# A change to a kernel

A Trainium2 kernel in raw Bass. Each change is traced through the code before it is run; then its result is given, and at the end why.

## The inputs

The reference program's inputs, by name, type and shape:

~~~text
x: float32 [2, 1024, 256]
ctx_1024: float32 [2, 77, 256]
L0_attn_g1: float32 [256]
L0_attn_Wq: float32 [1024, 256]
L0_attn_Wkv: float32 [128, 256]
L0_attn_Wout: float32 [256, 1024]
L0_attn_g2: float32 [256]
L0_xattn_W_q: float32 [256, 256]
L0_xattn_b_q: float32 [256]
L0_xattn_W_k: float32 [256, 256]
L0_xattn_b_k: float32 [256]
L0_xattn_W_v: float32 [256, 256]
L0_xattn_b_v: float32 [256]
L0_xattn_W_out: float32 [256, 256]
L0_xattn_b_out: float32 [256]
L0_ffn_w_router: float32 [256, 4]
L0_ffn_w_v: float32 [4, 256, 2048]
L0_ffn_w_proj: float32 [4, 1024, 256]
~~~

## The kernel

This version passes the check below. Parts that the changes do not touch are left out, as marked.

~~~python
from contextlib import ExitStack
import concourse.bass as bass
from concourse import mybir
F32 = mybir.dt.float32
F32R = mybir.dt.float32r
I32 = mybir.dt.int32
ACT = mybir.ActivationFunctionType
ALU = mybir.AluOpType
AX = mybir.AxisListType
P = 128
BATCH, SEQ, DIM = 2, 1024, 256
TOKENS = BATCH * SEQ
TILES = TOKENS // P
TPB = SEQ // P
CH = DIM // P
HEADS, DH = 16, 64
GROUPS = 4
HPG = HEADS // GROUPS
QKV = HEADS * DH + 2 * DH
NQ = 3
QB = QKV // NQ
CTX, CPAD = 77, 80
XH, XD = 16, 16
HK = XH * CPAD
HKC = HK // P
HALF = HKC // CH
SB = 4 * CTX
EXP, HID = 4, 1024
SORTED = TOKENS // P + EXP - 1
ROW = DIM + 1
EPS = 1e-5
SIM_SCALE = 16.0
RING = 4
KV = TPB + 2
XS = 4
WB = 3
STAGES = [
# ... lines 38 to 44 left out
    ("q_turn", 2, 1, 0.47), ("scores", 2, -2, 0.50), ("q_turn", 3, 1, 0.51), ("heads_out", 1, 0, 0.51),
    ("scores", 3, -2, 0.54), ("q_turn", 4, 1, 0.55), ("x1_stats", 0, -1, 0.56), ("qkv", 0, 2, 0.58),
    ("xattn_out", 0, -3, 0.61), ("qkv", 1, 2, 0.62), ("probs_exp", 0, -2, 0.64), ("qkv", 2, 2, 0.66),
    ("z2_norm", 0, -1, 0.68), ("probs_sum", 0, -2, 0.69), ("qkv_squares", 0, 2, 0.72),
    ("x2_logits", 0, -3, 0.74), ("heads_out", 2, 0, 0.76), ("qkv_sums", 0, 2, 0.78),
]
READER = {
    "z_turn": ["act"], "qkv": ["act"] * 3, "q_turn": ["act"] * 5,
    "heads_out": ["dve"] * 4, "out_turn": ["act"] * 2, "out_proj": ["dve"], "z2_turn": ["act"],
    "xq": ["act"], "scores": ["dve"] * 4, "probs_turn": ["act"] * 3, "probs_v": ["dve"], "xo_turn": ["act"],
    "xattn_out": ["dve"], "v_turn": ["act"] * 3,
}
LN = 4
AHEAD = 3
LATER = {"pe": 0, "dve": 2, "act": 3, "pool": 3}
AT_THE_END = {"xattn_out": 0.61, "x2_logits": 0.74}
UNITS = 2 * EXP * CH
EARLY = [("weights_high", 0, TILES, 6), ("weights_high", 1, TILES, 6), ("weights_low", 0, TILES, 7),
# ... lines 63 to 66 left out
EARLY_UNITS = 8
RAW = 4
IDLE_POSITIONS = 8
MIN_POSITIONS = 8
FIRST_SLOT, LAST_SLOT = -2, TILES - 1 + 3
def plan_steps():
    steps, start = [], []
    for t in range(TILES):
        for g in range(GROUPS):
            start.append(len(steps))
            steps += [(t, g, j) for j in range(t % TPB + 1)]
    start.append(len(steps))
    return steps, start
def plan_side(start, freed):
    positions, side = [], []
    counts = {e: sum(1 for q, _ in freed if q == e) for e in ("act", "dve")}
    def fill(name, part):
        if name not in READER:
            return None
        e = READER[name][part]
        counts[e] += 1
        freed.append((e, counts[e]))
        return len(freed) - 1
    for slot in range(FIRST_SLOT, LAST_SLOT + 1):
        if 0 <= slot < TILES:
            own = range(start[GROUPS * slot], start[GROUPS * (slot + 1)])
            ks = []
            most = len(own) - AHEAD
            for n, k in enumerate(own[:most]):
                ks += [k] + [None] * (max(most, MIN_POSITIONS - AHEAD) * (n + 1) // most - len(ks) - 1)
            ks += own[most:]
        else:
            ks = [None] * IDLE_POSITIONS
        here = [[] for _ in ks]
        placed = []
        for name, part, shift, at in STAGES:
            n = int(at * len(ks))
            if name == "heads_out" and shift == 0 and 0 <= slot < TILES:
                n = max(n, ks.index(start[GROUPS * slot + part + 1] - 1) + 1)
            if slot > TILES and name in AT_THE_END:
                at = AT_THE_END[name]
                n = int(at * len(ks))
            placed.append((n, at, name, part, slot + shift))
        for n, at, name, part, t in sorted(placed):
            if not 0 <= t < TILES:
                continue
            here[n].append((name, part, t))
        for name, n, its_slot, at in EARLY:
            if slot == its_slot:
                here[at].append((name, n, TILES))
        if slot < 0:
            b = slot - FIRST_SLOT
            for n in range(3):
                here[2 + n].append(("v_turn", n, b))
            if b == BATCH - 1:
                ks += [None] * max(LATER.values())
                here += [[] for _ in range(max(LATER.values()))]
        positions += ks
        side += [[(name, part, t, fill(name, part)) for name, part, t in stages] for stages in here]
    return positions, side
def build(nc, x, wqkv_t, wout_t, g1, g2, ctx_t, xwq_t, xwk_t, xwv_t, xwout_t, biases, xbout,
          wr_t, w_v, w_proj, out):
    steps, group_start = plan_steps()
    N_STEPS = len(steps)
    freed = [("dve", m + 1) for m in range(2 * CH)]
    positions, side = plan_side(group_start, freed)
    group_end = {group_start[n + 1] - 1: n for n in range(len(group_start) - 1)}
    job_of = {(name, part, t): job for here in side for name, part, t, job in here}
    N_SIDE = len(freed)
    x_rows = x.rearrange("(t p) d -> p t d", p=P)
    with ExitStack() as keep:
        def sem(name):
            return keep.enter_context(nc.semaphore(name))
        def sb(ctx, name, shape, dt=F32):
            return ctx.enter_context(nc.sbuf_tensor(name, shape, dt))
# ... lines 142 to 148 left out
        xall = sb(keep, "xall", [P, TILES, ROW])
        ident = sb(keep, "ident", [P, P])
        half = sb(keep, "half", [P, HEADS + 2])
# ... lines 152 to 172 left out
        wk = sb(early, "wk", [P, CH, DIM])
        wv = sb(early, "wv", [P, CH, DIM])
        ctxs = sb(early, "ctxs", [P, CH, BATCH * CTX])
        kvT = sb(early, "kvT", [P, 4, BATCH, CPAD])
# ... lines 177 to 183 left out
        on = [sb(early, f"on{n}", [P, HEADS * DH]) for n in range(2)]
# ... lines 185 to 204 left out
        bcol = sb(early, "bcol", [P, 3, CH])
# ... lines 206 to 209 left out
        g1c = sb(early, "g1c", [P, CH])
        g2b = sb(early, "g2b", [P, DIM])
        boutb = sb(early, "boutb", [P, DIM])
        wrb = sb(early, "wrb", [P, EXP, DIM])
        stat = sb(early, "stat", [P, TILES, 6])
        mv = sb(early, "mv", [P, TILES, 2])
        rin = sb(early, "rin", [P, TILES])
        rstd = sb(early, "rstd", [P, TILES])
# ... lines 218 to 248 left out
        late.close()
        S = [keep.enter_context(nc.psum_tensor(f"S{n}", [P, 512], F32)) for n in range(AHEAD)]
        O = [keep.enter_context(nc.psum_tensor(f"O{n}", [P, 512], F32)) for n in range(2)]
        W = [keep.enter_context(nc.psum_tensor(f"W{n}", [P, 512], F32)) for n in range(WB)]
        HT = [W[2], S[2]]
        sorted_rows = nc.dram_tensor("sorted_rows", [SORTED * P, ROW], F32, kind="Internal").ap()
        x_in = [sem(f"x_in{b}") for b in range(BATCH)]
        w_in = sem("w_in")
        wk_in = sem("wk_in")
        wo_in = sem("wo_in")
        rows_in = sem("rows_in")
        consts = sem("consts")
        spread = sem("spread")
        dconst = sem("dconst")
        wq_scaled = sem("wq_scaled")
        side_ready = sem("side_ready")
        act_freed = sem("act_freed")
        dve_freed = sem("dve_freed")
        own_ok = sem("own_ok")
        bd_ready = sem("bd_ready")
        xq_ready = sem("xq_ready")
        xo_ready = sem("xo_ready")
        stats_ok = sem("stats_ok")
        stats_in = sem("stats_in")
        rstd_ok = sem("rstd_ok")
# ... lines 274 to 335 left out
        block = keep.enter_context(nc.Block())
        def freed_wait(eng, job):
            if job >= WB:
                who, n = freed[job - WB]
                eng.wait_ge(act_freed if who == "act" else dve_freed, n)
        def store(pool, n):
            pool.wait_ge(res_ready, n + 1)
            pool.indirect_dma_start(out=out, out_offset=bass.IndirectOffsetOnAxis(
                ap=xs[:, n % XS, DIM:ROW].bitcast(I32), axis=0), in_=res[:, n % 2, :], in_offset=None,
                bounds_check=TOKENS - 1, oob_is_err=False).then_inc(stored[n % 2], 16)
        def program(engine):
            for n in range(len(positions) + LATER[engine]):
                k = positions[n] if n < len(positions) else None
                m = n - LATER[engine]
                yield k, side[m] if m >= 0 else []
        def freed_count(name, part, t):
            return freed[job_of[name, part, t]][1]
        def job_count(name, part, t):
            return job_of[name, part, t] + 1
        @block.sync
        def _(sp):
            def load_x(b):
                sp.dma_start(xall[:, b * TPB:(b + 1) * TPB, 0:DIM], x_rows[:, b * TPB:(b + 1) * TPB, :])\
                    .then_inc(x_in[b], 16)
            load_x(0)
            sp.dma_start(wk[:], xwk_t.rearrange("(c p) n -> p c n", p=P)).then_inc(wk_in, 16)
            sp.dma_start(wv[:], xwv_t.rearrange("(c p) n -> p c n", p=P)).then_inc(wk_in, 16)
            sp.dma_start(ctxs[:], ctx_t.rearrange("(c p) n -> p c n", p=P)).then_inc(wk_in, 16)
            sp.dma_start(bcol[:], biases).then_inc(wk_in, 16)
            sp.dma_start(wq2[:], xwq_t.rearrange("(c p) n -> p c n", p=P)).then_inc(wk_in, 16)
            sp.dma_start(wo2[:], xwout_t.rearrange("(c p) n -> p c n", p=P)).then_inc(wk_in, 16)
            load_x(1)
            sp.dma_start(wout[:], wout_t.rearrange("(c p) n -> p c n", p=P)).then_inc(wo_in, 16)
            sp.wait_ge(consts, 11)
            for n in range(SORTED):
                sp.dma_start(sorted_rows[n * P:(n + 1) * P, :], pad_row[:]).then_inc(pad_out, 16)
            sp.wait_ge(pv_done, N_STEPS)
            sp.wait_ge(v_ready, 2 * TILES)
            for n in range(UNITS):
                e, c, a = n // (2 * CH), n // 2 % CH, n % 2
                if n >= RAW:
                    sp.wait_ge(wlo_ready, n - RAW + 1)
                sp.dma_start(raw[:, n % RAW, :], w_v[e, c * P:(c + 1) * P, a * HID:(a + 1) * HID])\
                    .then_inc(raw_in[n % RAW], 16)
                if RAW <= n + 1 < RAW + EXP:
                    e = n + 1 - RAW
                    sp.dma_start(wps[:, e], w_proj[e].rearrange("(c p) n -> p c n", p=P)).then_inc(ffn_w, 16)
            sp.wait_ge(scattered, 16 * TILES)
            for n in range(SORTED):
                if n >= XS:
                    sp.wait_ge(stored[(n - XS) % 2], 16 * ((n - XS) // 2 + 1))
                sp.dma_start(xs[:, n % XS, :], sorted_rows[n * P:(n + 1) * P, :]).then_inc(xs_in[n % XS], 16)
        @block.gpsimd
        def _(pool):
            nc.gpsimd.memset(ident[:], 0.0).then_inc(consts, 1)
            nc.gpsimd.memset(tri[:], 1.0).then_inc(consts, 1)
            nc.gpsimd.memset(own[:], 1.0).then_inc(consts, 1)
            nc.gpsimd.memset(half[:], -0.5).then_inc(consts, 1)
            nc.gpsimd.memset(ones[:], 1.0).then_inc(consts, 1)
            nc.gpsimd.memset(pad_row[:], 0.0).then_inc(consts, 1)
            nc.gpsimd.memset(g2b[0:1, 0:1], 0.0).then_inc(consts, 1)
            pool.wait_ge(consts, 7)
            nc.gpsimd.affine_select(out=ident[:], in_=ident[:], compare_op=ALU.not_equal, fill=1.0, base=0,
                                    pattern=[[-1, P]], channel_multiplier=1).then_inc(consts, 1)
            nc.gpsimd.affine_select(out=tri[:], in_=tri[:], compare_op=ALU.is_gt, fill=0.0, base=0,
                                    pattern=[[1, P]], channel_multiplier=-1).then_inc(consts, 1)
            nc.gpsimd.affine_select(out=own[:], in_=own[:], compare_op=ALU.is_ge, fill=0.0, base=0,
                                    pattern=[[-XD, 8], [0, CPAD]], channel_multiplier=1).then_inc(own_ok, 1)
            pool.wait_ge(own_ok, 1)
            nc.gpsimd.affine_select(out=own[:], in_=own[:], compare_op=ALU.is_ge, fill=0.0, base=XD - 1,
                                    pattern=[[XD, 8], [0, CPAD]], channel_multiplier=-1).then_inc(own_ok, 1)
            nc.gpsimd.iota(xall[:, :, DIM:ROW].bitcast(I32), pattern=[[P, TILES], [0, 1]], base=0,
                           channel_multiplier=1).then_inc(consts, 1)
            nc.gpsimd.iota(pad_row[:, DIM:ROW].bitcast(I32), pattern=[[0, 1]], base=TOKENS,
                           channel_multiplier=0).then_inc(consts, 1)
            pool.dma_start(g2b[0:1, :], g2.rearrange("(a n) -> a n", a=1)).then_inc(rows_in, 16)
            pool.dma_start(boutb[0:1, :], xbout.rearrange("(a n) -> a n", a=1)).then_inc(rows_in, 16)
            pool.dma_start(wrb[0:1, :, :], wr_t.rearrange("(a e) n -> a e n", a=1)).then_inc(rows_in, 16)
            pool.wait_ge(consts, 11)
            for b in range(BATCH):
                pool.wait_ge(stats_in, b + 1)
                here = slice(b * TPB, (b + 1) * TPB)
                nc.gpsimd.tensor_tensor(rstd[:, here], rin[:, here], half[:, 0:TPB], ALU.pow).then_inc(rstd_ok, 1)
            pool.wait_ge(rows_in, 48)
            nc.gpsimd.partition_broadcast(g2b[:], g2b[0:1, :]).then_inc(spread, 1)
            nc.gpsimd.partition_broadcast(boutb[:], boutb[0:1, :]).then_inc(spread, 1)
            nc.gpsimd.partition_broadcast(wrb[:].rearrange("p e n -> p (e n)"),
                                          wrb[0:1].rearrange("p e n -> p (e n)")).then_inc(spread, 1)
            n_root = 0
            def root():
                nonlocal n_root
                n_root += 1
                pool.wait_ge(ln_step, n_root)
                nc.gpsimd.tensor_tensor(rs2[:, n_root % LN, :], ri2[:, n_root % LN, :], half[:, 0:1], ALU.pow).then_inc(ln_root, 1)
            for k, stages in program("pool"):
                if k is not None and steps[k][2] == steps[k][0] % TPB:
                    pool.wait_ge(p_ready, k + 1)
                    blk = pr[:, k % RING, :].rearrange("p (h q) -> p h q", h=HPG)
                    nc.gpsimd.affine_select(out=blk, in_=blk, compare_op=ALU.is_ge, fill=0.0, base=0,
                                            pattern=[[0, HPG], [1, P]], channel_multiplier=-1).then_inc(masked, 1)
                for name, part, t, job in stages:
                    if name == "qkv_sums":
                        pool.wait_ge(ssc_ready, t + 1)
                        if t >= 1:
                            pool.wait_ge(qn_ready, t)
                        nc.gpsimd.tensor_tensor(rn[:, 0:HEADS + 1], ssc[:, 0:HEADS + 1], half[:, 0:HEADS + 1],
                                                ALU.pow).then_inc(rn_ready, 1)
                    elif name == "q_low":
                        pool.wait_ge(qhi_ready, t + 1)
                        pool.wait_ge(qlo_ready, t + 1)
                        if t >= KV:
                            pool.wait_ge(pv_done, group_start[GROUPS * TPB * ((t - KV) // TPB + 1)])
                        vs = t % KV
                        nc.gpsimd.tensor_copy(vhi[:, vs, 0:DH], qhl[:, HEADS + 1, 0, :].bitcast(F32)).then_inc(v_ready, 1)
                        nc.gpsimd.tensor_copy(vlo[:, vs, 0:DH], qhl[:, HEADS + 1, 1, :].bitcast(F32)).then_inc(v_ready, 1)
                    elif name == "out_proj":
                        root()
                    elif name == "xa_norm":
                        pool.wait_ge(xa_ready, t + 1)
                        nc.gpsimd.tensor_tensor(xa[:], xa[:], g2b[:], ALU.mult).then_inc(xa_step, 1)
                        pool.wait_ge(xa_step, t + 1)
                        nc.gpsimd.tensor_tensor(xall[:, t, 0:DIM], xall[:, t, 0:DIM], xa[:], ALU.add)\
                            .then_inc(x1_ready, 1)
                    elif name == "x1_stats":
                        root()
# ... lines 461 to 468 left out
            pool.wait_ge(logit_ready, TILES)
            nc.gpsimd.iota(tnum_i[:], pattern=[[1, SORTED + 1]], base=0, channel_multiplier=0).then_inc(tile_num, 1)
            pool.wait_ge(pos_ready, 1)
            for t in range(TILES):
                pool.indirect_dma_start(out=sorted_rows, out_offset=bass.IndirectOffsetOnAxis(ap=pos_i[:, t:t + 1], axis=0),
                                        in_=xall[:, t, :], in_offset=None).then_inc(scattered, 16)
            for n in range(SORTED):
                pool.wait_ge(f_step, n + 1)
                nc.gpsimd.tensor_tensor(frs[:], fri[:], half[:, 0:1], ALU.pow).then_inc(f_root, 1)
                if n >= 2:
                    store(pool, n - 2)
# ... lines 480 to 484 left out
        def _(act):
            def carry_off(G_):
                act.wait_ge(pv_done, group_start[G_ + 1])
                if G_ >= 2:
                    act.wait_ge(rl_ready, G_ - 1)
                nc.scalar.copy(oT[0:DH + 1, G_ % 2, :], O[G_ % 2][0:DH + 1, :]).then_inc(ot_ready, 1)
            def weights_high(n):
                act.wait_ge(raw_in[n % RAW], 16 * (n // RAW + 1))
                nc.scalar.copy(whl[:, n, 0, :], raw[:, n % RAW, :]).then_inc(whi_ready, 1)
            act.dma_start(wqkv[:], wqkv_t.rearrange("(c p) n -> p c n", p=P)).then_inc(w_in, 16)
            act.dma_start(g1c[:], g1).then_inc(w_in, 16)
            for n, (k, stages) in enumerate(program("act")):
                if k is not None:
                    act.wait_ge(s_ready, k + 1)
                    if k >= RING:
                        act.wait_ge(pl_ready, k - RING + 1)
                    nc.scalar.activation(pr[:, k % RING, :], S[k % AHEAD][:], ACT.Exp, scale=SIM_SCALE)\
# ... lines 502 to 504 left out
                for name, part, t, job in stages:
                    if name == "z_turn":
                        act.wait_ge(side_ready, job + 1)
                        if t >= 1:
                            act.wait_ge(side_ready, job_count("qkv", 2, t - 1))
                        nc.scalar.copy(zT[:].rearrange("p c n -> p (c n)"), W[job % WB][:, 0:DIM]).then_inc(act_freed, 1)
                    elif name == "qkv":
# ... lines 512 to 516 left out
                    elif name == "qkv_squares":
                        act.wait_ge(act_freed, freed_count("qkv", 2, t))
                        if t >= 1:
                            act.wait_ge(ss_ready, t)
# ... lines 521 to 590 left out
            def rows_high(n):
                act.wait_ge(f_turn, n + 1)
                if n >= 1:
                    act.wait_ge(up_ready, 2 * n)
                nc.scalar.copy(fzh[:].rearrange("p c n -> p (c n)"), W[0][:, 0:DIM]).then_inc(fzh_ready, 1)
            def hidden_out(n):
                for c in range(2):
                    act.wait_ge(h_turned, 2 * n + c + 1)
                    if n >= 1 and c == 0:
                        act.wait_ge(down_ready, n)
                    nc.scalar.copy(hT[:, 4 * c:4 * c + 4, :].rearrange("p c q -> p (c q)"), HT[c][:]).then_inc(hT_ready, 1)
# ... lines 602 to 614 left out
        def _(dve):
# ... lines 616 to 618 left out
            def own_step(ins):
                nonlocal n_self
                n_self += 1
                ins.then_inc(ln_self, 1)
                dve.wait_ge(ln_self, n_self)
            def root_of(src):
                nonlocal n_ln
                n_ln += 1
                n = n_ln % LN
                own_step(nc.vector.bn_stats(st2[:], src))
                own_step(nc.vector.bn_aggr(mv2[:, n, :], st2[:]))
                if n_ln > LN:
                    dve.wait_ge(ln_root, n_ln - LN)
                nc.vector.tensor_scalar(ri2[:, n, :], mv2[:, n, 1:2], EPS, None, ALU.add).then_inc(ln_step, 1)
            def normed(out_, src):
                nonlocal n_used
                n_used += 1
                dve.wait_ge(ln_root, n_used)
                return nc.vector.tensor_scalar(out_, src, mv2[:, n_used % LN, 0:1], rs2[:, n_used % LN, :],
                                               ALU.subtract, ALU.mult)
            def weights_low(n):
                dve.wait_ge(whi_ready, n + 1)
                nc.vector.tensor_tensor(whl[:, n, 1, :], raw[:, n % RAW, :], whl[:, n, 0, :].bitcast(F32),
                                        ALU.subtract).then_inc(wlo_ready, 1)
            nc.vector.memset(floor[:, 0:HEADS], 3.90625e-27).then_inc(dconst, 1)
            nc.vector.memset(floor[:, HEADS:HEADS + 2], 1e-24).then_inc(dconst, 1)
            nc.vector.memset(rn[:], 1.0).then_inc(dconst, 1)
            nc.vector.memset(kvT[:], 0.0).then_inc(dconst, 1)
            nc.vector.memset(sc[:, :, CTX:CPAD], 0.0).then_inc(dconst, 1)
            dve.wait_ge(dconst, 5)
            def statistics(b):
                dve.wait_ge(x_in[b], 16)
                for t in range(b * TPB, (b + 1) * TPB):
                    nc.vector.bn_stats(stat[:, t, :], xall[:, t, 0:DIM]).then_inc(stats_ok, 1)
                for t in range(b * TPB, (b + 1) * TPB):
                    dve.wait_ge(stats_ok, t + b * TPB + 1)
                    nc.vector.bn_aggr(mv[:, t, :], stat[:, t, :]).then_inc(stats_ok, 1)
                dve.wait_ge(stats_ok, 2 * TPB * (b + 1))
                here = slice(b * TPB, (b + 1) * TPB)
                nc.vector.tensor_scalar(rin[:, here], mv[:, here, 1], 1.0 + EPS, EPS * EPS, ALU.mult, ALU.add)\
                    .then_inc(stats_in, 1)
            statistics(0)
            dve.wait_ge(wk_in, 16 * 6)
            for m in range(4):
                dve.wait_ge(side_ready, m + 1)
                src = W[m % WB][:, 0:BATCH * CTX].rearrange("p (b k) -> p b k", b=BATCH)
                nc.vector.tensor_scalar(kvT[:, m, :, 0:CTX], src, bcol[:, 1 + m // CH, m % CH:m % CH + 1],
                                        0.25 if m < CH else 1.0, ALU.add, ALU.mult).then_inc(dve_freed, 1)
            dve.wait_ge(dve_freed, 4)
            dve.wait_ge(own_ok, 2)
            dve.wait_ge(consts, 11)
            def blocks(b):
                for m in range(CH):
                    for dst, src in ((kbd, m), (vbd, CH + m)):
                        nc.vector.tensor_tensor(dst[:, b, m], own[:], kvT[:, src, b, :].unsqueeze(1).broadcast_to([P, 8, CPAD]),
                                                ALU.mult).then_inc(bd_ready, 1)
            blocks(0)
            nc.vector.memset(vhi[:, :, DH:DH + 2].bitcast(F32), 1.0).then_inc(dconst, 1)
            nc.vector.memset(vlo[:, :, DH:DH + 2].bitcast(F32), 0.0).then_inc(dconst, 1)
            dve.wait_ge(w_in, 32)
            for c in range(CH):
                nc.vector.tensor_scalar(wqkv[:, c, :], wqkv[:, c, :], g1c[:, c:c + 1], None, ALU.mult).then_inc(wq_scaled, 1)
            blocks(1)
            statistics(1)
            diag = 0
            for k, stages in program("dve"):
                if k is not None:
                    t, _, j = steps[k]
                    if j == t % TPB:
                        diag += 1
# ... lines 689 to 692 left out
                        dve.wait_ge(pv_done, k - RING + 1)
                    nc.vector.tensor_copy(ph[:, k % RING, :], pr[:, k % RING, :]).then_inc(ph_ready, 1)
                    dve.wait_ge(ph_ready, k + 1)
                    nc.vector.tensor_tensor(pl[:, k % RING, :], pr[:, k % RING, :], ph[:, k % RING, :].bitcast(F32),
                                            ALU.subtract).then_inc(pl_ready, 1)
                for name, part, t, job in stages:
                    if name == "norm_x":
                        if t % TPB == 0:
                            dve.wait_ge(rstd_ok, t // TPB + 1)
                        if t >= 2:
                            dve.wait_ge(side_ready, job_count("z_turn", 0, t - 2))
                        nc.vector.tensor_scalar(z[t % 2][:], xall[:, t, 0:DIM], mv[:, t, 0:1], rstd[:, t:t + 1],
                                                ALU.subtract, ALU.mult).then_inc(z_ready, 1)
                    elif name == "qkv_sums":
                        dve.wait_ge(sq_ready, t + 1)
# ... lines 708 to 712 left out
                        if t >= 1:
                            dve.wait_ge(rn_ready, t)
                        nc.vector.tensor_tensor(ssc[:], ss[:], floor[:], ALU.max).then_inc(ssc_ready, 1)
                    elif name == "q_norm":
                        dve.wait_ge(rn_ready, t + 1)
# ... lines 718 to 780 left out
                    elif name == "probs_v":
# ... lines 782 to 785 left out
                        nc.vector.tensor_tensor(xo[:].rearrange("p (h d) -> p h d", d=XD),
                                                W[job % WB][:, 0:DIM].rearrange("p (h d) -> p h d", d=XD),
                                                rsm[:].unsqueeze(2).broadcast_to([P, XH, XD]), ALU.mult)\
                            .then_inc(dve_freed, 1)
                    elif name == "xattn_out":
                        dve.wait_ge(side_ready, job + 1)
                        dve.wait_ge(x1b_ready, t + 1)
                        nc.vector.tensor_tensor(xall[:, t, 0:DIM], xall[:, t, 0:DIM], W[job % WB][:, 0:DIM], ALU.add)\
                            .then_inc(dve_freed, 1)
                        dve.wait_ge(dve_freed, freed[job][1])
                        dve.sem_inc(x2_ready, 1)
                        root_of(xall[:, t, 0:DIM])
                    elif name == "weights_low":
                        weights_low(part)
                    elif name == "x2_logits":
                        dve.wait_ge(spread, 3)
                        normed(z3[:], xall[:, t, 0:DIM]).then_inc(z3_ready, 1)
                        dve.wait_ge(z3_ready, t + 1)
                        for e in range(EXP):
                            last = nc.vector.tensor_tensor_reduce(junk[:], z3[:], wrb[:, e, :], 1.0, 0.0, ALU.mult, ALU.add,
                                                                  logits[:, t, e:e + 1])
                            own_step(last)
                        dve.sem_inc(logit_ready, 1)
            n_r = 0
            def r(ins):
                nonlocal n_r
                n_r += 1
                ins.then_inc(route, 1)
                dve.wait_ge(route, n_r)
# ... lines 815 to 858 left out
            def f(ins):
                nonlocal n_f
                n_f += 1
                ins.then_inc(f_self, 1)
                dve.wait_ge(f_self, n_f)
            for n in range(EARLY_UNITS, UNITS):
                weights_low(n)
            def norm_rows(n):
                src = xs[:, n % XS, 0:DIM]
                dve.wait_ge(xs_in[n % XS], 16 * (n // XS + 1))
                f(nc.vector.bn_stats(fst[:], src))
                f(nc.vector.bn_aggr(fmv[:], fst[:]))
                nc.vector.tensor_scalar(fri[:], fmv[:, 1:2], EPS, None, ALU.add).then_inc(f_step, 1)
                dve.wait_ge(f_root, n + 1)
                if n >= 1:
                    dve.wait_ge(f_turn, n)
                nc.vector.tensor_scalar(fz[:], src, fmv[:, 0:1], frs[:], ALU.subtract, ALU.mult).then_inc(fz_ready, 1)
            def rows_low(n):
                dve.wait_ge(fzh_ready, n + 1)
                nc.vector.tensor_tensor(fzl[:].rearrange("p c n -> p (c n)"), W[0][:, 0:DIM],
                                        fzh[:].rearrange("p c n -> p (c n)").bitcast(F32), ALU.subtract)\
                    .then_inc(fzT_ready, 1)
            def add_rows(n):
                dve.wait_ge(down_ready, n + 1)
                if n >= 2:
                    dve.wait_ge(stored[n % 2], 16 * (n // 2))
                nc.vector.tensor_tensor(res[:, n % 2, :], xs[:, n % XS, 0:DIM], W[1][:, 0:DIM], ALU.add)\
                    .then_inc(res_ready, 1)
            norm_rows(0)
            rows_low(0)
            for n in range(SORTED):
                if n + 1 < SORTED:
                    norm_rows(n + 1)
                for c in range(2):
                    dve.wait_ge(gate_ready, 2 * n + c + 1)
                    dve.wait_ge(up_ready, 2 * n + 2)
                    nc.vector.tensor_tensor(gate[:, n % 2, c * 512:(c + 1) * 512], gate[:, n % 2, c * 512:(c + 1) * 512],
                                            O[c][:], ALU.mult).then_inc(h_ready, 1)
                if n + 1 < SORTED:
                    rows_low(n + 1)
                if n >= 1:
                    add_rows(n - 1)
            add_rows(SORTED - 1)
        @block.tensor
        def _(pe):
            pe.wait_ge(wk_in, 16 * 6)
            pe.wait_ge(consts, 11)
            for m in range(2 * CH):
                freed_wait(pe, m)
                wt = wk if m < CH else wv
                for c in range(CH):
                    mm = nc.tensor.matmul(W[m % WB][:, 0:BATCH * CTX], wt[:, c, (m % CH) * P:(m % CH + 1) * P], ctxs[:, c, :],
                                          start=c == 0, stop=c == CH - 1)
                mm.then_inc(side_ready, 1)
            def scores_of(k):
                t, g, j = steps[k]
                if k >= AHEAD:
                    pe.wait_ge(p_ready, k - AHEAD + 1)
                if g == 0 and j == 0:
                    pe.wait_ge(act_freed, freed_count("q_turn", 4, t))
                ks = (t - t % TPB + j) % KV
                q = qT[t % 2][:, HPG * g:HPG * (g + 1), :].rearrange("p h q -> p (h q)")
                nc.tensor.matmul(S[k % AHEAD][:], kT[:, ks, 0, :], q, start=True, stop=False)
                nc.tensor.matmul(S[k % AHEAD][:], kT[:, ks, 1, :], q, start=False, stop=True).then_inc(s_ready, 1)
            def values_of(k):
                t, g, j = steps[k]
                G_ = GROUPS * t + g
# ... lines 926 to 937 left out
                pe.wait_ge(pl_ready, k + 1)
                nc.tensor.matmul(o, vhi[:, vs, 0:DH + 1], pl[:, k % RING, :], start=False, stop=last).then_inc(pv_done, 1)
            for k, stages in program("pe"):
                if k == 0:
                    for n in range(AHEAD):
                        scores_of(n)
                if k is not None:
                    values_of(k)
                    if k + AHEAD < N_STEPS:
                        scores_of(k + AHEAD)
                for name, part, t, job in stages:
                    b = t // TPB
                    if name == "v_turn":
                        pe.wait_ge(bd_ready, 2 * CH * (t + 1))
                        freed_wait(pe, job)
                        for c in range(4 * part, min(4 * part + 4, HKC)):
                            mm = nc.tensor.transpose(W[job % WB][:, (c - 4 * part) * P:(c - 4 * part + 1) * P],
                                                     vbd[:, t, c // HALF].rearrange("p h k -> p (h k)")[:, c % HALF * P:(c % HALF + 1) * P],
                                                     ident[:])
                        mm.then_inc(side_ready, 1)
                    elif name == "z_turn":
                        pe.wait_ge(z_ready, t + 1)
                        freed_wait(pe, job)
                        for c in range(CH):
                            mm = nc.tensor.transpose(W[job % WB][:, c * P:(c + 1) * P], z[t % 2][:, c * P:(c + 1) * P], ident[:])
                        mm.then_inc(side_ready, 1)
                    elif name == "qkv":
                        pe.wait_ge(wq_scaled, CH)
                        pe.wait_ge(act_freed, freed_count("z_turn", 0, t))
                        freed_wait(pe, job)
                        for c in range(CH):
                            mm = nc.tensor.matmul(W[job % WB][:, 0:QB], zT[:, c, :], wqkv[:, c, part * QB:(part + 1) * QB],
# ... lines 970 to 988 left out
                    elif name == "out_turn":
                        pe.wait_ge(dve_freed, freed_count("heads_out", 3, t))
                        freed_wait(pe, job)
                        for c in range(4):
                            mm = nc.tensor.transpose(W[job % WB][:, c * P:(c + 1) * P],
                                                     on[t % 2][:, (4 * part + c) * P:(4 * part + c + 1) * P], ident[:])
                        mm.then_inc(side_ready, 1)
                    elif name == "out_proj":
                        pe.wait_ge(wo_in, 16)
                        pe.wait_ge(act_freed, freed_count("out_turn", 1, t))
                        freed_wait(pe, job)
                        for c in range(8):
                            mm = nc.tensor.matmul(W[job % WB][:, 0:DIM], onT[:, c, :], wout[:, c, :], start=c == 0, stop=c == 7)
                        mm.then_inc(side_ready, 1)
                    elif name == "z2_turn":
                        pe.wait_ge(z2_ready, t + 1)
                        freed_wait(pe, job)
                        for c in range(CH):
                            mm = nc.tensor.transpose(W[job % WB][:, c * P:(c + 1) * P], z2[:, c * P:(c + 1) * P], ident[:])
                        mm.then_inc(side_ready, 1)
                    elif name == "xq":
                        pe.wait_ge(act_freed, freed_count("z2_turn", 0, t))
                        freed_wait(pe, job)
                        for m in range(CH):
                            for c in range(CH):
                                mm = nc.tensor.matmul(W[job % WB][:, m * P:(m + 1) * P], wq2[:, c, m * P:(m + 1) * P], z2T[:, c, :],
                                                      start=c == 0, stop=c == CH - 1)
                        mm.then_inc(side_ready, 1)
                    elif name == "scores":
                        pe.wait_ge(bd_ready, 2 * CH * (b + 1))
                        pe.wait_ge(xq_ready, t + 1)
                        pe.wait_ge(act_freed, freed_count("xq", 0, t))
                        freed_wait(pe, job)
                        nc.tensor.matmul(W[job % WB][:, 0:SB], qx[:, part // 2, :],
                                         kbd[:, b, part // 2, 4 * (part % 2):4 * (part % 2) + 4, 0:CTX],
                                         start=True, stop=True).then_inc(side_ready, 1)
                    elif name == "probs_turn":
                        pe.wait_ge(pe_ready, t + 1)
                        pn = sc[:].rearrange("p h k -> p (h k)")
                        freed_wait(pe, job)
                        for c in range(4 * part, min(4 * part + 4, HKC)):
                            mm = nc.tensor.transpose(W[job % WB][:, (c - 4 * part) * P:(c - 4 * part + 1) * P],
# ... lines 1031 to 1064 left out
            def turn_rows(n):
                pe.wait_ge(fz_ready, n + 1)
                if n >= 1:
                    pe.wait_ge(fzT_ready, n)
                for c in range(CH):
                    mm = nc.tensor.transpose(W[0][:, c * P:(c + 1) * P], fz[:, c * P:(c + 1) * P], ident[:])
                mm.then_inc(f_turn, 1)
# ... lines 1072 to 1086 left out
            def turn_hidden(n):
                pe.wait_ge(h_ready, 2 * n + 2)
                for q in range(2):
                    if n >= 1:
                        pe.wait_ge(hT_ready, 2 * (n - 1) + q + 1)
                    for c in range(4):
                        mm = nc.tensor.transpose(HT[q][:, c * P:(c + 1) * P],
                                                 gate[:, n % 2, (4 * q + c) * P:(4 * q + c + 1) * P], ident[:])
                    mm.then_inc(h_turned, 1)
            def down(n, expert):
                if n >= 1:
                    pe.wait_ge(res_ready, n)
                flat = wps[:].rearrange("p e c n -> p (e c n)")
                for c in range(HID // P):
                    if c % 4 == 0:
                        pe.wait_ge(hT_ready, 2 * n + c // 4 + 1)
                    at = expert * (HID // P * DIM) + c * DIM
                    mm = nc.tensor.matmul(W[1][:, 0:DIM], hT[:, c, :], flat[:, bass.ds(at, DIM)],
                                          start=c == 0, stop=c == HID // P - 1)
                mm.then_inc(down_ready, 1)
# ... lines 1107 to 1118 left out
ONEHOT_STEPS = 10
ROUTE_STEPS = 34
def kernel(**inputs):
# ... lines 1122 to 1145 left out
    for name, a in arrays.items():
        a = np.ascontiguousarray(a)
        feed[f"in_{name}"] = a
        args[name] = nc.dram_tensor(f"in_{name}", a.shape, mybir.dt.from_np(a.dtype), kind="ExternalInput").ap()
    out = nc.dram_tensor("out_0", (TOKENS, DIM), F32, kind="ExternalOutput").ap()
# ... lines 1151 to 1154 left out
~~~

## The check

Each version is built for the chip and then run in the instruction-level simulator with its race detector on. The run must end, and the outputs must be finite and agree with the reference within bounds. A version can fail by a data race, a semaphore race, a deadlock, NaN or inf, wrong values, a read of memory that it has not written, or a refusal by the build. The simulator fills memory that was never written with NaN and refuses most reads of bytes that still belong to an earlier tile. The race detector takes semaphore waits and drains, with what follows from them, as order. Queue order serves between TensorE's matmuls and transposes, except in the row-tile case below; on another engine it does not order a compute instruction's write after an earlier compute instruction's read, whatever the distance. It also counts as data races, when nothing orders them, two engines on one PSUM bank and 32-partition quadrant, reads included; two matmuls from different row tiles of one tiling mode into one bank and quadrant; and two Pool instructions in which different Q7 cores both read or both write the same 16 partitions, the cores being counted from each operand's start partition. A wait on an engine's compute instruction covers its earlier compute instructions. Most reads of SBUF or PSUM bytes last written under another tensor's name are refused, padding included.

## Change 1, to the kernel above

~~~diff
--- before.py
+++ after.py
@@ -48,8 +48,12 @@
     ("z2_norm", 0, -1, 0.68), ("probs_sum", 0, -2, 0.69), ("qkv_squares", 0, 2, 0.72),
     ("x2_logits", 0, -3, 0.74), ("heads_out", 2, 0, 0.76), ("qkv_sums", 0, 2, 0.78),
 ]
+X_PARTS = [(0, 2), (2, TPB), (TPB, TILES)]
+ONCE = [("kv", 0, -2, 6, 0), ("kv", 1, -2, 6, 0), ("kv", 2, -2, 7, 0), ("kv", 3, -2, 7, 0),
+        ("stats", 1, -2, 7, 0), ("blocks", 0, -1, 7, 0), ("stats", 2, 3, 3, 0), ("blocks", 0, 4, 3, 1)]
+ONCE += [("v_turn", n, slot, 5 + n, b) for b, slot in ((0, 0), (1, 5)) for n in range(3)]
 READER = {
-    "z_turn": ["act"], "qkv": ["act"] * 3, "q_turn": ["act"] * 5,
+    "kv": ["dve"] * 4, "z_turn": ["act"], "qkv": ["act"] * 3, "q_turn": ["act"] * 5,
     "heads_out": ["dve"] * 4, "out_turn": ["act"] * 2, "out_proj": ["dve"], "z2_turn": ["act"],
     "xq": ["act"], "scores": ["dve"] * 4, "probs_turn": ["act"] * 3, "probs_v": ["dve"], "xo_turn": ["act"],
     "xattn_out": ["dve"], "v_turn": ["act"] * 3,
@@ -114,13 +118,12 @@
         for name, n, its_slot, at in EARLY:
             if slot == its_slot:
                 here[at].append((name, n, TILES))
-        if slot < 0:
-            b = slot - FIRST_SLOT
-            for n in range(3):
-                here[2 + n].append(("v_turn", n, b))
-            if b == BATCH - 1:
-                ks += [None] * max(LATER.values())
-                here += [[] for _ in range(max(LATER.values()))]
+        for name, n, its_slot, at, b in ONCE:
+            if slot == its_slot:
+                here[at].append((name, n, b))
+        if slot == -1:
+            ks += [None] * max(LATER.values())
+            here += [[] for _ in range(max(LATER.values()))]
         positions += ks
         side += [[(name, part, t, fill(name, part)) for name, part, t in stages] for stages in here]
     return positions, side
@@ -128,7 +131,7 @@
           wr_t, w_v, w_proj, out):
     steps, group_start = plan_steps()
     N_STEPS = len(steps)
-    freed = [("dve", m + 1) for m in range(2 * CH)]
+    freed = []
     positions, side = plan_side(group_start, freed)
     group_end = {group_start[n + 1] - 1: n for n in range(len(group_start) - 1)}
     job_of = {(name, part, t): job for here in side for name, part, t, job in here}
@@ -252,18 +255,18 @@
         W = [keep.enter_context(nc.psum_tensor(f"W{n}", [P, 512], F32)) for n in range(WB)]
         HT = [W[2], S[2]]
         sorted_rows = nc.dram_tensor("sorted_rows", [SORTED * P, ROW], F32, kind="Internal").ap()
-        x_in = [sem(f"x_in{b}") for b in range(BATCH)]
+        x_in = [sem(f"x_in{n}") for n in range(len(X_PARTS))]
         w_in = sem("w_in")
         wk_in = sem("wk_in")
         wo_in = sem("wo_in")
         rows_in = sem("rows_in")
         consts = sem("consts")
-        spread = sem("spread")
         dconst = sem("dconst")
         wq_scaled = sem("wq_scaled")
         side_ready = sem("side_ready")
         act_freed = sem("act_freed")
         dve_freed = sem("dve_freed")
+        kv_in = sem("kv_in")
         own_ok = sem("own_ok")
         bd_ready = sem("bd_ready")
         xq_ready = sem("xq_ready")
@@ -354,19 +357,24 @@
             return job_of[name, part, t] + 1
         @block.sync
         def _(sp):
-            def load_x(b):
-                sp.dma_start(xall[:, b * TPB:(b + 1) * TPB, 0:DIM], x_rows[:, b * TPB:(b + 1) * TPB, :])\
-                    .then_inc(x_in[b], 16)
+            def load_x(n):
+                lo, hi = X_PARTS[n]
+                sp.dma_start(xall[:, lo:hi, 0:DIM], x_rows[:, lo:hi, :]).then_inc(x_in[n], 16)
             load_x(0)
-            sp.dma_start(wk[:], xwk_t.rearrange("(c p) n -> p c n", p=P)).then_inc(wk_in, 16)
-            sp.dma_start(wv[:], xwv_t.rearrange("(c p) n -> p c n", p=P)).then_inc(wk_in, 16)
-            sp.dma_start(ctxs[:], ctx_t.rearrange("(c p) n -> p c n", p=P)).then_inc(wk_in, 16)
-            sp.dma_start(bcol[:], biases).then_inc(wk_in, 16)
+            sp.dma_start(wk[:], xwk_t.rearrange("(c p) n -> p c n", p=P)).then_inc(kv_in, 16)
+            sp.dma_start(wv[:], xwv_t.rearrange("(c p) n -> p c n", p=P)).then_inc(kv_in, 16)
+            sp.dma_start(ctxs[:], ctx_t.rearrange("(c p) n -> p c n", p=P)).then_inc(kv_in, 16)
+            sp.dma_start(bcol[:], biases).then_inc(kv_in, 16)
+            load_x(1)
             sp.dma_start(wq2[:], xwq_t.rearrange("(c p) n -> p c n", p=P)).then_inc(wk_in, 16)
             sp.dma_start(wo2[:], xwout_t.rearrange("(c p) n -> p c n", p=P)).then_inc(wk_in, 16)
-            load_x(1)
             sp.dma_start(wout[:], wout_t.rearrange("(c p) n -> p c n", p=P)).then_inc(wo_in, 16)
-            sp.wait_ge(consts, 11)
+            sp.dma_start(g2b[:], g2.rearrange("(a n) -> a n", a=1).broadcast_to([P, DIM])).then_inc(rows_in, 16)
+            sp.dma_start(boutb[:], xbout.rearrange("(a n) -> a n", a=1).broadcast_to([P, DIM])).then_inc(rows_in, 16)
+            sp.dma_start(wrb[:], wr_t.rearrange("(a e) n -> a e n", a=1).broadcast_to([P, EXP, DIM])).then_inc(rows_in, 16)
+            load_x(2)
+            sp.wait_ge(x_in[2], 16)
+            sp.wait_ge(consts, 10)
             for n in range(SORTED):
                 sp.dma_start(sorted_rows[n * P:(n + 1) * P, :], pad_row[:]).then_inc(pad_out, 16)
             sp.wait_ge(pv_done, N_STEPS)
@@ -393,8 +401,7 @@
             nc.gpsimd.memset(half[:], -0.5).then_inc(consts, 1)
             nc.gpsimd.memset(ones[:], 1.0).then_inc(consts, 1)
             nc.gpsimd.memset(pad_row[:], 0.0).then_inc(consts, 1)
-            nc.gpsimd.memset(g2b[0:1, 0:1], 0.0).then_inc(consts, 1)
-            pool.wait_ge(consts, 7)
+            pool.wait_ge(consts, 6)
             nc.gpsimd.affine_select(out=ident[:], in_=ident[:], compare_op=ALU.not_equal, fill=1.0, base=0,
                                     pattern=[[-1, P]], channel_multiplier=1).then_inc(consts, 1)
             nc.gpsimd.affine_select(out=tri[:], in_=tri[:], compare_op=ALU.is_gt, fill=0.0, base=0,
@@ -408,19 +415,12 @@
                            channel_multiplier=1).then_inc(consts, 1)
             nc.gpsimd.iota(pad_row[:, DIM:ROW].bitcast(I32), pattern=[[0, 1]], base=TOKENS,
                            channel_multiplier=0).then_inc(consts, 1)
-            pool.dma_start(g2b[0:1, :], g2.rearrange("(a n) -> a n", a=1)).then_inc(rows_in, 16)
-            pool.dma_start(boutb[0:1, :], xbout.rearrange("(a n) -> a n", a=1)).then_inc(rows_in, 16)
-            pool.dma_start(wrb[0:1, :, :], wr_t.rearrange("(a e) n -> a e n", a=1)).then_inc(rows_in, 16)
-            pool.wait_ge(consts, 11)
-            for b in range(BATCH):
-                pool.wait_ge(stats_in, b + 1)
-                here = slice(b * TPB, (b + 1) * TPB)
-                nc.gpsimd.tensor_tensor(rstd[:, here], rin[:, here], half[:, 0:TPB], ALU.pow).then_inc(rstd_ok, 1)
-            pool.wait_ge(rows_in, 48)
-            nc.gpsimd.partition_broadcast(g2b[:], g2b[0:1, :]).then_inc(spread, 1)
-            nc.gpsimd.partition_broadcast(boutb[:], boutb[0:1, :]).then_inc(spread, 1)
-            nc.gpsimd.partition_broadcast(wrb[:].rearrange("p e n -> p (e n)"),
-                                          wrb[0:1].rearrange("p e n -> p (e n)")).then_inc(spread, 1)
+            pool.wait_ge(consts, 10)
+            def roots_of_x(n):
+                lo, hi = X_PARTS[n]
+                pool.wait_ge(stats_in, n + 1)
+                nc.gpsimd.tensor_tensor(rstd[:, lo:hi], rin[:, lo:hi], half[:, 0:hi - lo], ALU.pow).then_inc(rstd_ok, 1)
+            roots_of_x(0)
             n_root = 0
             def root():
                 nonlocal n_root
@@ -434,7 +434,9 @@
                     nc.gpsimd.affine_select(out=blk, in_=blk, compare_op=ALU.is_ge, fill=0.0, base=0,
                                             pattern=[[0, HPG], [1, P]], channel_multiplier=-1).then_inc(masked, 1)
                 for name, part, t, job in stages:
-                    if name == "qkv_sums":
+                    if name == "stats":
+                        roots_of_x(part)
+                    elif name == "qkv_sums":
                         pool.wait_ge(ssc_ready, t + 1)
                         if t >= 1:
                             pool.wait_ge(qn_ready, t)
@@ -451,6 +453,7 @@
                     elif name == "out_proj":
                         root()
                     elif name == "xa_norm":
+                        pool.wait_ge(rows_in, 48)
                         pool.wait_ge(xa_ready, t + 1)
                         nc.gpsimd.tensor_tensor(xa[:], xa[:], g2b[:], ALU.mult).then_inc(xa_step, 1)
                         pool.wait_ge(xa_step, t + 1)
@@ -491,8 +494,8 @@
             def weights_high(n):
                 act.wait_ge(raw_in[n % RAW], 16 * (n // RAW + 1))
                 nc.scalar.copy(whl[:, n, 0, :], raw[:, n % RAW, :]).then_inc(whi_ready, 1)
+            act.dma_start(g1c[:], g1).then_inc(w_in, 16)
             act.dma_start(wqkv[:], wqkv_t.rearrange("(c p) n -> p c n", p=P)).then_inc(w_in, 16)
-            act.dma_start(g1c[:], g1).then_inc(w_in, 16)
             for n, (k, stages) in enumerate(program("act")):
                 if k is not None:
                     act.wait_ge(s_ready, k + 1)
@@ -646,40 +649,28 @@
             nc.vector.memset(kvT[:], 0.0).then_inc(dconst, 1)
             nc.vector.memset(sc[:, :, CTX:CPAD], 0.0).then_inc(dconst, 1)
             dve.wait_ge(dconst, 5)
-            def statistics(b):
-                dve.wait_ge(x_in[b], 16)
-                for t in range(b * TPB, (b + 1) * TPB):
+            def statistics(n):
+                lo, hi = X_PARTS[n]
+                dve.wait_ge(x_in[n], 16)
+                for t in range(lo, hi):
                     nc.vector.bn_stats(stat[:, t, :], xall[:, t, 0:DIM]).then_inc(stats_ok, 1)
-                for t in range(b * TPB, (b + 1) * TPB):
-                    dve.wait_ge(stats_ok, t + b * TPB + 1)
+                for t in range(lo, hi):
+                    dve.wait_ge(stats_ok, t + lo + 1)
                     nc.vector.bn_aggr(mv[:, t, :], stat[:, t, :]).then_inc(stats_ok, 1)
-                dve.wait_ge(stats_ok, 2 * TPB * (b + 1))
-                here = slice(b * TPB, (b + 1) * TPB)
-                nc.vector.tensor_scalar(rin[:, here], mv[:, here, 1], 1.0 + EPS, EPS * EPS, ALU.mult, ALU.add)\
+                dve.wait_ge(stats_ok, 2 * hi)
+                nc.vector.tensor_scalar(rin[:, lo:hi], mv[:, lo:hi, 1], 1.0 + EPS, EPS * EPS, ALU.mult, ALU.add)\
                     .then_inc(stats_in, 1)
-            statistics(0)
-            dve.wait_ge(wk_in, 16 * 6)
-            for m in range(4):
-                dve.wait_ge(side_ready, m + 1)
-                src = W[m % WB][:, 0:BATCH * CTX].rearrange("p (b k) -> p b k", b=BATCH)
-                nc.vector.tensor_scalar(kvT[:, m, :, 0:CTX], src, bcol[:, 1 + m // CH, m % CH:m % CH + 1],
-                                        0.25 if m < CH else 1.0, ALU.add, ALU.mult).then_inc(dve_freed, 1)
-            dve.wait_ge(dve_freed, 4)
-            dve.wait_ge(own_ok, 2)
-            dve.wait_ge(consts, 11)
             def blocks(b):
                 for m in range(CH):
                     for dst, src in ((kbd, m), (vbd, CH + m)):
                         nc.vector.tensor_tensor(dst[:, b, m], own[:], kvT[:, src, b, :].unsqueeze(1).broadcast_to([P, 8, CPAD]),
                                                 ALU.mult).then_inc(bd_ready, 1)
-            blocks(0)
+            statistics(0)
             nc.vector.memset(vhi[:, :, DH:DH + 2].bitcast(F32), 1.0).then_inc(dconst, 1)
             nc.vector.memset(vlo[:, :, DH:DH + 2].bitcast(F32), 0.0).then_inc(dconst, 1)
             dve.wait_ge(w_in, 32)
             for c in range(CH):
                 nc.vector.tensor_scalar(wqkv[:, c, :], wqkv[:, c, :], g1c[:, c:c + 1], None, ALU.mult).then_inc(wq_scaled, 1)
-            blocks(1)
-            statistics(1)
             diag = 0
             for k, stages in program("dve"):
                 if k is not None:
@@ -696,9 +687,19 @@
                     nc.vector.tensor_tensor(pl[:, k % RING, :], pr[:, k % RING, :], ph[:, k % RING, :].bitcast(F32),
                                             ALU.subtract).then_inc(pl_ready, 1)
                 for name, part, t, job in stages:
-                    if name == "norm_x":
-                        if t % TPB == 0:
-                            dve.wait_ge(rstd_ok, t // TPB + 1)
+                    if name == "stats":
+                        statistics(part)
+                    elif name == "kv":
+                        dve.wait_ge(side_ready, job + 1)
+                        src = W[job % WB][:, 0:BATCH * CTX].rearrange("p (b k) -> p b k", b=BATCH)
+                        nc.vector.tensor_scalar(kvT[:, part, :, 0:CTX], src, bcol[:, 1 + part // CH, part % CH:part % CH + 1],
+                                                0.25 if part < CH else 1.0, ALU.add, ALU.mult).then_inc(dve_freed, 1)
+                    elif name == "blocks":
+                        dve.wait_ge(dve_freed, freed_count("kv", 3, 0))
+                        dve.wait_ge(own_ok, 2)
+                        blocks(t)
+                    elif name == "norm_x":
+                        dve.wait_ge(rstd_ok, 1 + sum(t >= hi for _, hi in X_PARTS))
                         if t >= 2:
                             dve.wait_ge(side_ready, job_count("z_turn", 0, t - 2))
                         nc.vector.tensor_scalar(z[t % 2][:], xall[:, t, 0:DIM], mv[:, t, 0:1], rstd[:, t:t + 1],
@@ -798,7 +799,7 @@
                     elif name == "weights_low":
                         weights_low(part)
                     elif name == "x2_logits":
-                        dve.wait_ge(spread, 3)
+                        dve.wait_ge(rows_in, 48)
                         normed(z3[:], xall[:, t, 0:DIM]).then_inc(z3_ready, 1)
                         dve.wait_ge(z3_ready, t + 1)
                         for e in range(EXP):
@@ -901,15 +902,7 @@
             add_rows(SORTED - 1)
         @block.tensor
         def _(pe):
-            pe.wait_ge(wk_in, 16 * 6)
-            pe.wait_ge(consts, 11)
-            for m in range(2 * CH):
-                freed_wait(pe, m)
-                wt = wk if m < CH else wv
-                for c in range(CH):
-                    mm = nc.tensor.matmul(W[m % WB][:, 0:BATCH * CTX], wt[:, c, (m % CH) * P:(m % CH + 1) * P], ctxs[:, c, :],
-                                          start=c == 0, stop=c == CH - 1)
-                mm.then_inc(side_ready, 1)
+            pe.wait_ge(consts, 10)
             def scores_of(k):
                 t, g, j = steps[k]
                 if k >= AHEAD:
@@ -947,7 +940,15 @@
                         scores_of(k + AHEAD)
                 for name, part, t, job in stages:
                     b = t // TPB
-                    if name == "v_turn":
+                    if name == "kv":
+                        pe.wait_ge(kv_in, 64)
+                        freed_wait(pe, job)
+                        wt = wk if part < CH else wv
+                        for c in range(CH):
+                            mm = nc.tensor.matmul(W[job % WB][:, 0:BATCH * CTX], wt[:, c, (part % CH) * P:(part % CH + 1) * P],
+                                                  ctxs[:, c, :], start=c == 0, stop=c == CH - 1)
+                        mm.then_inc(side_ready, 1)
+                    elif name == "v_turn":
                         pe.wait_ge(bd_ready, 2 * CH * (t + 1))
                         freed_wait(pe, job)
                         for c in range(4 * part, min(4 * part + 4, HKC)):
@@ -1007,6 +1008,7 @@
                             mm = nc.tensor.transpose(W[job % WB][:, c * P:(c + 1) * P], z2[:, c * P:(c + 1) * P], ident[:])
                         mm.then_inc(side_ready, 1)
                     elif name == "xq":
+                        pe.wait_ge(wk_in, 32)
                         pe.wait_ge(act_freed, freed_count("z2_turn", 0, t))
                         freed_wait(pe, job)
                         for m in range(CH):
~~~

### Trace

1. Hunks in order.
- `X_PARTS` (tiles 0-1, 2-7, 8-15), `ONCE`, a `"kv"` entry in `READER`.
- `plan_side`: `v_turn` moves to slots 0 and 5; three idle positions stay after slot -1. `freed` starts empty.
- Semaphores: three `x_in`, new `kv_in`, no `spread`.
- SP: DMAs regrouped; `g2b`, `boutb`, `wrb` filled by broadcast; waits `x_in[2]` and `consts` 10.
- Pool: one memset, three row DMAs and three broadcasts gone; `roots_of_x`; `xa_norm` waits `rows_in` 48.
- ACT: its two DMAs swap.
- DVE: `statistics(n)` by part; `kv`, `blocks`, `stats` become stages; `norm_x` and `x2_logits` wait differently.
- PE: `consts` 10; `kv` is a stage using `W[job % WB]`; `xq` waits `wk_in` 32.

2. Constants. Pool increments `consts` by six memsets (ident, tri, own, half, ones, pad_row), then two `affine_select`, then two `iota`: 6, 8, 10. The waits printed are 6 and 10, so all are reachable and exact. The removed memset wrote only `g2b`, now fully written by DMA.

3. DMA semaphores. `kv_in` receives wk, wv, ctxs, bcol: 64, and PE waits 64. `wk_in` receives wq2, wo2: 32, waited at `xq`. `rows_in` receives three: 48. `w_in` still gets 32, waited by DVE at 32. Every wait is for the full total, so completion out of order cannot meet it early; the Trainium skill's page "DMA: Bandwidth & Descriptors" states that only the full count means that all data landed. Each `x_in[n]` has a single DMA and a wait of 16.

4. Are the broadcast DMAs legal? `g2.rearrange("(a n) -> a n", a=1).broadcast_to([P, DIM])` gives step 0 on a source of 128 rows; the destination names each element once. `wr_t` becomes [1, 4, 256], then [128, 4, 256], the shape of `wrb`. The same skill page allows a source to repeat, and no cast occurs. SP may issue it.

5. Indices of the plan. Slots -2 and -1 have 8 positions, so `here[6]` and `here[7]` exist. Slot 0 owns 4 steps: `most` is 1, the first step is followed by `max(1, 5) - 0 - 1` = 4 Nones, then three steps: 8 positions, so v_turn at 5, 6, 7 fits. Slot 3 has 16 steps and slot 5 has 24. Global positions: slot -2 is 0-7, slot -1 is 8-15 plus 16-18 idle, slot 0 begins at 19. Keys such as `("kv", 3, 0)` and `("v_turn", 2, 1)` are unique.

6. Statistics. Part 0: `stats_ok` goes 1, 2 by bn_stats; waits t+0+1 = 1, 2; then 4 = 2*hi. Part 1 begins at 4: bn_stats brings it to 10; t=2 waits 5, t=7 waits 10; after bn_aggr 16 = 2*8. Part 2 begins at 16: t=8 waits 17, t=15 waits 24, end 32. The count before each part is 2*lo, so every wait names its own bn_stats. The three `half[:, 0:hi-lo]` widths are 2, 6 and 8, inside 18 columns.

7. Does `norm_x` see the right rstd? `1 + sum(t >= hi ...)` is 1 for t=0,1; 2 for t=2..7; 3 for t=8..15. The lines giving `norm_x` its shift are left out; `qkv` has shift 2 and FIRST_SLOT is -2, so t=0 must be normalized in slot -2, hence shift 2. Tile 2 comes in slot 0, its statistics in slot -2 at position 7 (DVE index 9, Pool index 10). Tile 8 comes in slot 6, its statistics in slot 3. Pool's stage waits `stats_in` from the DVE stage at the same position, which DVE reaches a position earlier. The DVE wait follows its own producer, so no cycle arises.

8. W banks. `fill` appends kv jobs in side order with DVE counts from 1, and DVE runs its stages in that order, so `dve_freed` values match. PE's `freed_wait(pe, job)` waits for job-3, and job-3 is the last holder of `W[job % 3]`. Thus a kv matmul cannot meet the ACT or DVE read of the preceding job in the bank. `side_ready` rises once per kv group (`mm.then_inc`), matching `job + 1`. The total number of jobs is the same, so the final bank assignment is too.

9. Could the lag cause a deadlock? PE at side position n may need an ACT read at n' <= n, which ACT performs at index n'+3 after its step there. PE has issued scores up to three steps past its last step before its side stages, and three positions hold at most three steps. ACT's `pl_ready` wait is four steps back, so it concerns position n-1 or before. DVE's side runs at index n'+2 and needs the step there exponentiated, also available. At slot -1 the last stage is at 15, done by DVE at 17, before k=0 at 19: the three Nones remain. v_turn for b=0 at PE index 24 needs `bd_ready` 4 from DVE's `blocks(0)` at side 15, DVE index 17, with no step before it. b=1 in slot 5 needs 8 from slot 4, position 3. Neither waits forward.

10. `blocks`. `dve.wait_ge(dve_freed, freed_count("kv", 3, 0))` covers all four kvT writes; the padding columns 77-79 come from the memset under `dconst` 5. `own_ok` 2 covers the second select on `own`. The removed `consts` wait on DVE: its first Pool wait is now `rstd_ok` in `norm_x`, issued by Pool after its own `consts` 10, so the constants are ordered anyway. The iota writes only column DIM of `xall`, which the printed DVE arithmetic does not touch.

11. Consumers of moved work. `scores` has shift -2, so tile 0 reads kbd in slot 2 and tile 8 in slot 10, guarded by `bd_ready` 4 and 8. Blocks and v_turn for both batches formerly preceded all steps, so their destinations hold both batches at once; b=1 in slot 5 therefore overwrites nothing live. `probs_v`'s wait is among the left-out lines; v_turn copies come earlier in the ACT queue than the probs_turn copies of their batch. bcol: DVE's kv waits `side_ready` of a PE group issued after `kv_in` 64, and any later ACT reader gets the same through PE.

12. Rows. Pool reads g2b after its `rows_in` 48; DVE reads wrb after its own 48. The reader of boutb is not printed; `x1b_ready` precedes DVE's xattn_out, and `rows_in` is already met on Pool by then if it reads there. wo2 is used by PE after xq's `wk_in` 32.

13. vhi/vlo. Their memsets still precede the `wq_scaled` increments on DVE, and PE waits `wq_scaled` at `qkv` before any value matmul. Late tensors such as raw are loaded only after `pv_done` N_STEPS; wk, wv, ctxs, vbd and kvT are finished by slot 5, and PE's `bd_ready` 8 carries the DVE reads into that wait.

14. Weighing. No fault follows from the printed lines. The riskiest new access is the PE transpose of vbd inside the stepped region, closed by `pe.wait_ge(bd_ready, 2 * CH * (t + 1))`; next is kv in a rotating bank, closed by `freed_wait(pe, job)`. The remaining doubt lies in unprinted readers of boutb and the v_turn results. The forecast is a pass.

Verdict before the run: it passes the check (chance of passing: 86 in 100).

### Result

The version passed the check. It also gave the right result on a Trainium2 chip.

## Why change 1 passed

A near version failed with a semaphore race:

~~~text
SemaphoreRace: PE (I-6851) waits for semaphore $104 wk_in >= 64, which can be met by SP (I-53) (incremented it to 16), SP (I-54) (incremented it to 32), SP (I-55) (incremented it to 48), SP (I-56) (incremented it to 64) and also by SP (I-55) (incremented it to 48), SP (I-56) (incremented it to 64), SP (I-58) (incremented it to 80), SP (I-59) (incremented it to 96): on hardware the wait may pass after either.
~~~

From that version to this one:

~~~diff
--- before.py
+++ after.py
@@ -267,4 +267,5 @@
         act_freed = sem("act_freed")
         dve_freed = sem("dve_freed")
+        kv_in = sem("kv_in")
         own_ok = sem("own_ok")
         bd_ready = sem("bd_ready")
@@ -361,8 +362,8 @@
                 sp.dma_start(xall[:, lo:hi, 0:DIM], x_rows[:, lo:hi, :]).then_inc(x_in[n], 16)
             load_x(0)
-            sp.dma_start(wk[:], xwk_t.rearrange("(c p) n -> p c n", p=P)).then_inc(wk_in, 16)
-            sp.dma_start(wv[:], xwv_t.rearrange("(c p) n -> p c n", p=P)).then_inc(wk_in, 16)
-            sp.dma_start(ctxs[:], ctx_t.rearrange("(c p) n -> p c n", p=P)).then_inc(wk_in, 16)
-            sp.dma_start(bcol[:], biases).then_inc(wk_in, 16)
+            sp.dma_start(wk[:], xwk_t.rearrange("(c p) n -> p c n", p=P)).then_inc(kv_in, 16)
+            sp.dma_start(wv[:], xwv_t.rearrange("(c p) n -> p c n", p=P)).then_inc(kv_in, 16)
+            sp.dma_start(ctxs[:], ctx_t.rearrange("(c p) n -> p c n", p=P)).then_inc(kv_in, 16)
+            sp.dma_start(bcol[:], biases).then_inc(kv_in, 16)
             load_x(1)
             sp.dma_start(wq2[:], xwq_t.rearrange("(c p) n -> p c n", p=P)).then_inc(wk_in, 16)
@@ -941,5 +942,5 @@
                     b = t // TPB
                     if name == "kv":
-                        pe.wait_ge(wk_in, 16 * 4)
+                        pe.wait_ge(kv_in, 64)
                         freed_wait(pe, job)
                         wt = wk if part < CH else wv
@@ -1008,5 +1009,5 @@
                         mm.then_inc(side_ready, 1)
                     elif name == "xq":
-                        pe.wait_ge(wk_in, 16 * 6)
+                        pe.wait_ge(wk_in, 32)
                         pe.wait_ge(act_freed, freed_count("z2_turn", 0, t))
                         freed_wait(pe, job)
~~~

The easiest place to break was the split of one load group into an early part (wk, wv, ctxs, bcol) and a later part (wq2, wo2). The kernel before the change could share `wk_in`: both PE and DVE waited for `wk_in, 16 * 6`, which is 96, the full total of six DMAs.

The near version kept all six DMAs on `wk_in` but had the kv stage wait for `16 * 4`. Its message says that `wk_in >= 64` can be met by I-53 to I-56, and also by a set that includes I-58 and I-59, likely the wq2 and wo2 loads. The wait could then pass before wk or wv had landed.

The deciding rule comes from the message and from the Trainium skill's page "DMA: Bandwidth & Descriptors": DMA completion is not in order, each engine adds its own increment, and early increments of later DMAs can fill the count of a shared semaphore.

In this version the four kv loads increment `kv_in`, and `pe.wait_ge(kv_in, 64)` asks for 4 × 16, everything that semaphore ever receives. `pe.wait_ge(wk_in, 32)` asks for the full 2 × 16. `bcol` reaches DVE through PE's `side_ready`. The same holds for `rows_in` (48) and for each `x_in[n]` (16).

The trace in hindsight. The forecast was right. Step 3 decided it: it recounted 64, 32, 48, 32 and 16 as full totals and named completion out of order as the risk, which is what the near version's run shows. Step 14 ranked the vbd transpose and the rotating bank as riskiest and left this split out of its ranking.



Step 7 inferred the shift of `norm_x` from `qkv`, step 11 rested on the unprinted wait of `probs_v`, and step 12 guessed at the reader of `boutb` and the use of `wo2`. The pass settles these for the checker. The chip run shows a right result there, but does not show that each order is guaranteed.

To carry over. When a group of DMAs is split so that some are awaited earlier than others, check that each wait asks for the full total of its semaphore, or that each increment it does not count is ordered after the wait or after the increments it counts. A wait for part of a shared total, with another increment ordered after neither, does not say which loads have landed.
